# A change to a kernel

A Trainium2 kernel in raw Bass. Each change is traced through the code before it is run; then its result is given, and at the end why.

## The inputs

The reference program's inputs, by name, type and shape:

~~~text
x: float32 [16, 56, 256]
ctx_512: float32 [16, 1500, 64]
L0_attn_qn_g: float32 [256]
L0_attn_qn_b: float32 [256]
L0_attn_kvn_g: float32 [256]
L0_attn_kvn_b: float32 [256]
L0_attn_Wq: float32 [256, 256]
L0_attn_bq: float32 [256]
L0_attn_Wkv: float32 [256, 512]
L0_attn_bkv: float32 [512]
L0_attn_Wo: float32 [256, 256]
L0_attn_bo: float32 [256]
L0_attn_ln_g: float32 [16]
L0_attn_ln_b: float32 [16]
L0_xattn_Wq: float32 [2048, 256]
L0_xattn_w_kc_q: float32 [16, 128, 192]
L0_xattn_w_kc_kv: float32 [16, 128, 64]
L0_xattn_W_qr: float32 [16, 192, 64]
L0_xattn_W_kr: float32 [16, 64, 64]
L0_xattn_Wo: float32 [256, 2048]
L0_ffn_Wr: float32 [64, 256]
L0_ffn_router_bias: float32 [64]
L0_ffn_affinity: float32 [64, 4]
L0_ffn_te_W1: float32 [128, 256]
L0_ffn_te_b1: float32 [128]
L0_ffn_te_W2: float32 [4, 128]
L0_ffn_te_b2: float32 [4]
L0_ffn_Wg: float32 [64, 256, 64]
L0_ffn_Wu: float32 [64, 256, 64]
L0_ffn_Wd: float32 [64, 64, 256]
L0_ffn_Sg: float32 [2, 256, 256]
L0_ffn_Su: float32 [2, 256, 256]
L0_ffn_Sd: float32 [2, 256, 256]
L1_attn_Wq: float32 [256, 256]
L1_attn_Wkv: float32 [256, 64]
L1_attn_Wk: float32 [64, 256]
L1_attn_Wv: float32 [64, 256]
L1_attn_Wo: float32 [256, 256]
L1_xattn_Wq: float32 [2048, 256]
L1_xattn_w_kc_q: float32 [16, 128, 192]
L1_xattn_w_kc_kv: float32 [16, 128, 64]
L1_xattn_W_qr: float32 [16, 192, 64]
L1_xattn_W_kr: float32 [16, 64, 64]
L1_xattn_Wo: float32 [256, 2048]
L1_ffn_SU_ug: float32 [256]
L1_ffn_SU_dp: float32 [1024]
L1_ffn_Wscale_ug: float32 [2048]
L1_ffn_Wscale_dp: float32 [256]
L1_ffn_W_up: float32 [1024, 256]
L1_ffn_W_gate: float32 [1024, 256]
L1_ffn_W_down: float32 [256, 1024]
L2_attn_W_Q: float32 [16, 256, 128]
L2_attn_W_K: float32 [16, 256, 128]
L2_attn_W_V: float32 [16, 256, 128]
L2_attn_W_O: float32 [16, 128, 256]
L2_attn_b_Q: float32 [16, 128]
L2_attn_b_K: float32 [16, 128]
L2_attn_b_V: float32 [16, 128]
L2_attn_b_O: float32 [256]
L2_xattn_Wq: float32 [2048, 256]
L2_xattn_w_kc_q: float32 [16, 128, 192]
L2_xattn_w_kc_kv: float32 [16, 128, 64]
L2_xattn_W_qr: float32 [16, 192, 64]
L2_xattn_W_kr: float32 [16, 64, 64]
L2_xattn_Wo: float32 [256, 2048]
L2_ffn_w_gate: float32 [1024, 256]
L2_ffn_w_up: float32 [1024, 256]
L2_ffn_w_down: float32 [256, 1024]
L3_attn_Wu: float32 [256, 256]
L3_attn_bu: float32 [256]
L3_attn_Wv: float32 [256, 256]
L3_attn_bv: float32 [256]
L3_attn_Wg1: float32 [64, 256]
L3_attn_bg1: float32 [64]
L3_attn_Wg2: float32 [256, 64]
L3_attn_bg2: float32 [256]
L3_attn_conv_w: float32 [256, 1, 3]
L3_attn_conv_b: float32 [256]
L3_xattn_Wq: float32 [256, 256]
L3_xattn_Wkv_expand: float32 [512, 64]
L3_xattn_Wout: float32 [256, 256]
L3_ffn_gate_w: float32 [16, 256]
L3_ffn_gate_b: float32 [16]
L3_ffn_w1_shared: float32 [256, 176]
L3_ffn_w2_shared: float32 [176, 256]
L3_ffn_w3_shared: float32 [256, 176]
L3_ffn_w1_routed: float32 [16, 256, 176]
L3_ffn_w2_routed: float32 [16, 176, 256]
L3_ffn_w3_routed: float32 [16, 256, 176]
~~~

## The kernel

This version passes the check below. Parts that the changes do not touch are left out, as marked.

~~~python
from contextlib import ExitStack, contextmanager
import numpy as np
import concourse.bass as bass
from concourse import mybir
F32 = mybir.dt.float32
BF16 = mybir.dt.bfloat16
F16 = mybir.dt.float16
U32 = mybir.dt.uint32
ALU = mybir.AluOpType
ACT = mybir.ActivationFunctionType
AX = mybir.AxisListType
ds = bass.ds
B, S, D = 16, 56, 256
SP = 64
NT = B * SP // 128
NTOK = B * SP
DC = D // 128
HALF = 8
H, HD = 16, 16
LK = 1500
CW = 64
# ... lines 22 to 28 left out
    def sb(self, name, shape, dt=F32):
        return self.stack.enter_context(self.nc.sbuf_tensor(name, shape, dt))
    def ps(self, name, shape, dt=F32):
        return self.stack.enter_context(self.nc.psum_tensor(name, shape, dt))
    def sem(self, name):
        s = self.stack.enter_context(self.nc.semaphore(name))
        self.sems.append(s)
        return s
# ... lines 37 to 39 left out
        st = Held(nc, stack)
# ... lines 41 to 51 left out
def layernorm(nc, m, name, src, turn=True, loads=()):
    with Stage(nc) as st:
# ... lines 54 to 67 left out
        with nc.Block() as block:
            @block.sync
            def _(sp):
                for dst, source in loads:
                    sp.dma_start(dst, source).then_inc(loaded, 16)
# ... lines 73 to 75 left out
            def _(dve):
                for t in range(NT):
                    dve.bn_stats(stats[:, t, :], src[:, t, :]).then_inc(stats_done, 1)
# ... lines 79 to 86 left out
                for t in range(NT):
                    dve.tensor_scalar(m.xn[:, t, :], src[:, t, :], mv[:, t, 0:1], rstd[:, t:t + 1],
# ... lines 89 to 102 left out
            def _(pe):
                if turn:
                    for g in range(2):
                        pe.wait_ge(normed, 4 * g + 4)
                        for c in range(DC):
                            for k in range(4):
                                last = pe.transpose(tp[2 * g + c][:, k * 128:(k + 1) * 128],
                                                    m.xn[:, 4 * g + k, c * 128:(c + 1) * 128], m.ident[:])
# ... lines 111 to 135 left out
class Ending:
# ... lines 137 to 151 left out
    def fetch(self, sp):
        for dst, source in self.head.loads:
            sp.dma_start(dst, source).then_inc(self.loaded, 16)
# ... lines 155 to 179 left out
    def turns(self, pe, g):
# ... lines 181 to 186 left out
        for c in range(DC):
            for k in range(2):
                last = pe.transpose(ps[:, c * 256 + k * 128:c * 256 + (k + 1) * 128],
                                    self.m.xn[:, 2 * g + k, c * 128:(c + 1) * 128], self.m.ident[:])
# ... lines 191 to 196 left out
                 self.tp[g % len(self.tp)][:].rearrange("p (c n) -> p c n", c=DC)).then_inc(self.copied, 1)
    def scalar(self, act):
        for g in range(4):
            self.roots(act, g)
            if g > 0:
                self.copies(act, g - 1)
        self.copies(act, 3)
# ... lines 204 to 211 stand in the diff
        vb = st.sb(name + "v_blocks", [128, 2, 2, D])
        inv = st.sb(name + "inverse", [128, SP])
        S_ps = [st.ps(f"{name}S_ps{k}", [128, 2, 512]) for k in range(2)]
        T_ps = st.ps(name + "T_ps", [128, 8, 128])
        V_ps = st.ps(name + "V_ps", [128, 4, 128])
# ... lines 217 to 224 stand in the diff
        exps_ready = st.sem(name + "exps_ready")
        turned = st.sem(name + "turned")
        pt_ready = st.sem(name + "pt_ready")
        v_ready = st.sem(name + "v_ready")
        vb_ready = st.sem(name + "vb_ready")
        out_ready = st.sem(name + "out_ready")
        inv_ready = st.sem(name + "inv_ready")
# ... lines 232 to 241 stand in the diff
            @block.gpsimd
            def _(pool):
# ... lines 244 to 270 stand in the diff
                        pe.wait_ge(vb_ready, n)
                    if n > 2:
                        pe.wait_ge(normed, n - 2)
                    for b in range(2):
                        for c in range(vc):
                            for odd in range(2):
                                last = pe.matmul(V_ps[odd * SP:(odd + 1) * SP, b, 0:128],
                                                 vsrc[:, c, n * 128 + b * SP:n * 128 + (b + 1) * SP],
                                                 wv[:, c:c + 1, :].rearrange("k c (p two e) -> k c p two e", two=2, e=HD)[:, 0, :, odd, :],
                                                 start=(c == 0), stop=(c == vc - 1 and bv is None))
                        if bv is not None:
                            for odd in range(2):
                                last = pe.matmul(V_ps[odd * SP:(odd + 1) * SP, b, 0:128], m.ones_row[0:1, 0:SP],
                                                 bv.rearrange("k (p two e) -> k p two e", two=2, e=HD)[:, :, odd, :],
                                                 start=False, stop=True)
                    last.then_inc(v_ready, 1)
                def turn(n):
                    pe.wait_ge(exps_ready, n + 1)
                    if n > 0:
                        pe.wait_ge(pt_ready, n)
                    for p in range(8):
                        last = pe.transpose(T_ps[:, p, :], sm[:, n % 2, 2 * p:2 * p + 2, :].rearrange("q h k -> q (h k)"),
                                            m.ident[:])
                    last.then_inc(turned, 1)
                def values(n):
                    pe.wait_ge(pt_ready, n + 1)
                    pe.wait_ge(vb_ready, n + 1)
                    if n > 0:
                        pe.wait_ge(out_kept, n)
                        pe.wait_ge(inv_ready, n)
                    for pp in range(4):
                        for b in range(2):
                            for hf in range(2):
                                k = 32 * (2 * b + hf)
                                pe.matmul(A_ps[k:k + 32, 2, 0:SP], m.sum_four[:, pp, :],
                                          pt[:, n % 2, hf * 4 + pp, b * SP:(b + 1) * SP], start=(pp == 0), stop=(pp == 3))
                    for hf in range(2):
                        for b in range(2):
                            for pp in range(4):
                                last = pe.matmul(
                                    A_ps[32 * pp:32 * pp + 32, hf, b * SP:(b + 1) * SP],
                                    vb[:, n % 2, b, hf * 128 + pp * 32:hf * 128 + pp * 32 + 32],
                                    pt[:, n % 2, hf * 4 + pp, b * SP:(b + 1) * SP], start=True, stop=True)
                    last.then_inc(out_ready, 1)
                def spread(n):
# ... lines 316 to 320 left out
                    for hf in range(2):
                        for b in range(2):
                            last = pe.matmul(V_ps[:, 2 + hf, b * SP:(b + 1) * SP], m.spread_four[:, 2 * b + hf, :], inv[:],
# ... lines 324 to 330 left out
                    if n + 2 < NT:
                        scores(n + 2)
                    if n + 1 < NT:
                        v_tokens(n + 1)
                    if n > 0:
                        spread(n - 1)
                    values(n)
# ... lines 338 to 353 stand in the diff
                    dve.tensor_tensor(sm[:, n % 2], S_ps[n % 2][:].rearrange("q a (h k) -> q (a h) k", k=SP),
                                      top[:, n % 2].unsqueeze(2).to_broadcast([128, H, SP]), ALU.subtract).then_inc(shifted, 1)
                def invert(n):
                    dve.wait_ge(out_ready, n + 1)
                    if n > 0:
                        dve.wait_ge(inv_spread, n)
                    dve.reciprocal(inv[:], A_ps[:, 2, 0:SP]).then_inc(inv_ready, 1)
                def normalise(n):
                    dve.wait_ge(inv_spread, n + 1)
# ... lines 363 to 371 stand in the diff
                    if n + 2 < NT:
                        shift(n + 2)
                    if n > 0:
                        normalise(n - 1)
                    invert(n)
                normalise(NT - 1)
            @block.scalar
            def _(act):
                def keep_v(n):
# ... lines 381 to 387 left out
                    for odd in range(2):
                        rows_ = slice(odd * SP, (odd + 1) * SP)
                        last = act.copy(parity(vb[rows_, n % 2], odd),
                                        V_ps[rows_, 0:2, :].rearrange("k b (p e) -> k b p e", e=HD))
                    last.then_inc(vb_ready, 1)
                def exps(n):
                    act.wait_ge(shifted, n + 1)
                    act.activation(sm[:, n % 2], sm[:, n % 2], ACT.Exp, scale=scale).then_inc(exps_ready, 1)
# ... lines 396 to 399 left out
                for n in range(NT):
# ... lines 401 to 403 left out
                    act.copy(pt[:, n % 2], T_ps[:]).then_inc(pt_ready, 1)
# ... lines 405 to 410 left out
def project_add(nc, m, name, src, w, bias=None):
    cs = src.shape[1]
    head = m.line.follow()
    with Stage(nc) as st:
# ... lines 415 to 418 left out
        with nc.Block() as block:
# ... lines 420 to 424 left out
            def _(pe):
                for g in range(4):
                    for k in range(2):
                        t = 2 * g + k
                        for c in range(cs):
                            last = pe.matmul(ps[g][:, k, :], src[:, c, t * 128:(t + 1) * 128], w[:, c, :],
# ... lines 431 to 452 left out
def linear_turned(nc, m, name, jobs):
    with Stage(nc) as st:
# ... lines 455 to 458 left out
        parts = [(dst, pairs, bias, g) for dst, pairs, bias in jobs for g in range(2)]
        with nc.Block() as block:
            @block.tensor
            def _(pe):
                for n, (dst, pairs, bias, g) in enumerate(parts):
                    if n >= 8:
                        pe.wait_ge(kept_dve if n % 2 else kept_act, n // 2 - 3)
                    for k, (lhs, rhs) in enumerate(pairs):
                        last = pe.matmul(ps[n % 8][0:dst.shape[0], :], lhs, rhs[:, g * 512:(g + 1) * 512],
                                         start=(k == 0), stop=(k == len(pairs) - 1))
                    last.then_inc(product, 1)
            def out(n):
                dst, _, _, g = parts[n]
                return dst[:, g * 512:(g + 1) * 512], ps[n % 8][0:dst.shape[0], :]
# ... lines 473 to 488 left out
def l0_attention(nc, m, d):
    G = 32
    with Stage(nc) as st:
# ... lines 492 to 498 left out
        with Stage(nc) as s1:
# ... lines 500 to 505 left out
            cos = s1.sb("l0a_cos", [128, HD])
            sin = s1.sb("l0a_sin", [128, HD // 2])
            nsin = s1.sb("l0a_nsin", [128, HD // 2])
# ... lines 509 to 568 left out
            def heads(t):
                return t.rearrange("p (g e) -> p g e", e=HD)
            def pairs(t, odd):
                return t.rearrange("p (g i two) -> p g i two", i=HD // 2, two=2)[:, :, :, odd]
            def over(t, n):
                return t[:].unsqueeze(1).to_broadcast([128, G, n])
            def each(t):
                return t.unsqueeze(2).to_broadcast([128, G, HD])
            with nc.Block() as block:
                @block.sync
                def _(sp):
                    for dst, source in ((gains[:, 0], d["L0_attn_qn_g"]), (gains[:, 1], d["L0_attn_qn_b"]),
                                        (gains[:, 2], d["L0_attn_kvn_g"]), (gains[:, 3], d["L0_attn_kvn_b"])):
                        sp.dma_start(dst, source).then_inc(tables, 16)
# ... lines 583 to 587 left out
                    for dst, source in ((cos, d["rot_cos"]), (sin, d["rot_sin"]), (nsin, d["rot_nsin"])):
                        sp.dma_start(dst[:], source).then_inc(biases, 16)
                    for dst, source in ((lng[:], d["L0_attn_ln_gp"]), (lnb[:], d["L0_attn_ln_bp"]), (bv[:], d["L0_attn_bvp"]),
                                        (wo[:], d["L0_attn_Wo"]), (bo[:], d["L0_attn_bo"].rearrange("o n -> (o n)").partition_broadcast(128))):
                        sp.dma_start(dst, source).then_inc(outputs, 16)
                    sp.wait_ge(m.constants, 16 * 5)
                @block.vector
                def _(dve):
# ... lines 596 to 604 left out
                    def second_stats(g):
                        pair = slice(2 * g, 2 * g + 2)
# ... lines 607 to 623 left out
                    def shifts(g):
                        pair = slice(2 * g, 2 * g + 2)
# ... lines 626 to 630 left out
                    def centre(t):
# ... lines 632 to 634 left out
                        dve.scalar_tensor_tensor(heads(v[:, t]), each(sums[:, t]), -1.0 / HD, heads(v[:, t]),
# ... lines 636 to 665 left out
                    dve.tensor_scalar(factor[:], power[:], D * float(HD) ** -0.5 / HD, None, ALU.mult).then_inc(power_done, 1)
# ... lines 667 to 679 left out
                def _(act):
                    def root(g):
                        pair = slice(2 * g, 2 * g + 2)
                        act.wait_ge(var_ready, g + 1)
                        act.activation(std[:, 0, pair], std[:, 0, pair], ACT.Sqrt).then_inc(std_ready, 1)
                    def root2(g):
                        pair = slice(2 * g, 2 * g + 2)
# ... lines 687 to 693 left out
                    def gain(g):
# ... lines 695 to 697 left out
                        for k, dst in ((0, hq), (2, hkv)):
                            for c in range(DC):
                                act.activation(dst[:, c, g * 256:(g + 1) * 256], h_ps[g % 2][:, c * 256:(c + 1) * 256],
# ... lines 701 to 715 left out
                    def keep_turned(t):
# ... lines 717 to 719 left out
                        for k, dst in ((0, m.qt), (2, m.kt)):
                            act.activation(dst[:, :, t * 128:(t + 1) * 128], out_ps[t % 2][:, k:k + 2, :], ACT.Identity,
# ... lines 722 to 742 left out
                    act.activation(tok_scale[:], power[:], ACT.Sqrt, scale=D * float(HD) ** -0.5).then_inc(power_done, 1)
# ... lines 744 to 754 left out
                def _(pool):
                    pool.wait_ge(biases, 48)
                    for t in range(NT):
# ... lines 758 to 761 left out
                        pool.tensor_tensor(pairs(rot[:, b], 0), pairs(qk[:, b], 1), over(nsin, HD // 2), ALU.mult).then_inc(crossed, 1)
                        pool.tensor_tensor(pairs(rot[:, b], 1), pairs(qk[:, b], 0), over(sin, HD // 2), ALU.mult).then_inc(crossed, 1)
                        pool.tensor_tensor(heads(v[:, t]), heads(qk[:, b]), over(cos, HD), ALU.mult).then_inc(straight, 1)
# ... lines 765 to 768 left out
                    pool.tensor_tensor(m.x[:], m.x[:], xb[:].unsqueeze(1).to_broadcast([128, NT, D]), ALU.add)
                @block.tensor
                def _(pe):
                    def turn_h(g):
# ... lines 773 to 777 left out
                        for c in range(DC):
                            for k in range(2):
                                last = pe.transpose(h_ps[g % 2][:, c * 256 + k * 128:c * 256 + (k + 1) * 128],
                                                    m.xn[:, 2 * g + k, c * 128:(c + 1) * 128], m.ident[:])
                        last.then_inc(h_turned, 1)
                    def products(t):
# ... lines 784 to 790 left out
                        for k, (src, w) in enumerate(((hq, wq), (hkv, wkv))):
                            pe.matmul(ps[:, k * D:(k + 1) * D], first[:], bqk[:, k * D:(k + 1) * D], start=True, stop=False)
                            for c in range(DC):
                                last = pe.matmul(ps[:, k * D:(k + 1) * D], src[:, c, t * 128:(t + 1) * 128], w[:, c, 0:D],
                                                 start=False, stop=(c == DC - 1))
                        last.then_inc(product, 1)
                    def turn(t):
# ... lines 798 to 800 left out
                        for k in range(4):
                            last = pe.transpose(out_ps[t % 2][:, k, :], v[:, t, k * 128:(k + 1) * 128], m.ident[:])
# ... lines 803 to 812 left out
                    for c in range(DC):
                        last = pe.matmul(xb_ps[:, 0:D], bv[:, c:c + 1].to_broadcast([128, 128]), wo[:, c, :],
# ... lines 815 to 820 left out
        attention_core(nc, m, "l0a_c_", m.qt, m.kt, hkv, wkv[:, :, D:2 * D], None, HD ** -0.5)
        project_add(nc, m, "l0a_o_", m.at, wo)
def l1_attention(nc, m, d):
    with Stage(nc) as st:
# ... lines 825 to 832 left out
        both = range(DC)
        linear_turned(nc, m, "l1a_p1", [(lat[:, 0], [(wkv[:, c], m.ht[:, c]) for c in both], None)] + [
            (m.qt[:, j], [(wq[:, c, j * 128:(j + 1) * 128], m.ht[:, c]) for c in both], None) for j in both])
        linear_turned(nc, m, "l1a_p2", [
            (m.kt[:, j], [(wk[:, j * 128:(j + 1) * 128], lat[:, 0])], None) for j in both])
        attention_core(nc, m, "l1a_c_", m.qt, m.kt, lat, wv, None, HD ** -0.5)
        project_add(nc, m, "l1a_o_", m.at, wo)
def l3_cross(nc, m, d):
    with Stage(nc) as st:
# ... lines 842 to 849 left out
        both = range(DC)
        linear_turned(nc, m, "l3x_p", [
            (m.qt[:, j], [(wq[:, c, j * 128:(j + 1) * 128], m.ht[:, c]) for c in both], None) for j in both] + [
            (m.kt[:, j], [(wk[:, j * 128:(j + 1) * 128], ctx[:, 0])], None) for j in both])
        attention_core(nc, m, "l3x_c_", m.qt, m.kt, ctx, wv, None, HD ** -0.5)
# ... lines 855 to 891 left out
def plain_queries(nc, m, name, weights, qa, ahead):
    P = H // 2
    wq, wt, wr, loaded, arrivals = weights.wq, weights.wt, weights.wr, weights.loaded, weights.arrivals
    with Stage(nc) as st:
# ... lines 896 to 911 left out
        with nc.Block() as block:
            @block.sync
            def _(sp):
                ahead.fetch(sp)
                for i in range(3, P):
                    if i > 3:
                        sp.wait_ge(whole_ready, i - 3)
                    for dst, source in arrivals(i):
                        sp.dma_start(dst, source).then_inc(loaded[i % 4], 16)
# ... lines 921 to 1023 left out
def roped_queries(nc, m, name, weights, qa, ahead):
    wq, wr, loaded, arrivals = weights.wq, weights.wr, weights.loaded, weights.arrivals
    cos, sin = weights.cos, weights.sin
    with Stage(nc) as st:
# ... lines 1028 to 1044 left out
        with nc.Block() as block:
            @block.sync
            def _(sp):
                ahead.fetch(sp)
                for n in range(3, H):
                    if n > 3:
                        sp.wait_ge(big_ready, 2 * (n - 4) + 2)
                    for dst, source in arrivals(n):
                        sp.dma_start(dst, source).then_inc(loaded[n % 4], 16)
# ... lines 1054 to 1125 left out
            def _(dve):
                for n in range(H):
                    for g in range(2):
# ... lines 1129 to 1133 left out
                        for lh in range(2):
                            big = rows(big_ps[g][:, lh, 0:HALF * S], g)
                            dve.tensor_tensor(rows(straight[:, n % 2, g, lh], g), big,
                                              cos[:, lh].unsqueeze(1).to_broadcast([RQ, HALF, S]), ALU.mult)
                            last = dve.tensor_tensor(rows(crossed[:, g, 1 - lh], g), big,
                                                     sin[:, lh].unsqueeze(1).to_broadcast([RQ, HALF, S]), ALU.mult)
# ... lines 1140 to 1147 left out
class Ahead:
    def __init__(self, nc, st, name, m, ctx, w_v, w_o):
        self.m, self.ctx, self.w_v, self.w_o = m, ctx, w_v, w_o
        self.kt = st.sb(name + "kt", [128, 2, KJ // 2 * KP])
# ... lines 1152 to 1166 left out
    def fetch_keys(self, sp, b):
        sp.dma_start(self.kt[:, b % 2], self.m.kt_dram[b]).then_inc(self.kv_loaded[b % 2], 16)
# ... lines 1169 to 1195 left out
def attend(nc, m, name, qa, ct, w2, space, ahead):
# ... lines 1197 to 1201 left out
    ctx, kt, v = ahead.ctx, ahead.kt, ahead.v
# ... lines 1203 to 1207 left out
    with Stage(nc) as st:
# ... lines 1209 to 1213 left out
        S_ps = st.ps(name + "S_ps", [128, 4, 512])
        T_ps = st.ps(name + "T_ps", [128, 3, 512])
# ... lines 1216 to 1243 left out
        def turned_part(g, k):
            if k < 6:
                return T_ps[0:KP, g].rearrange("p (j q) -> p j q", q=128)
            return T_ps[0:KP, g].rearrange("p (j o q) -> p j o q", q=64, o=2)
        with nc.Block() as block:
            @block.sync
            def _(sp):
                def fetch_queries(b):
                    half = slice(b // HALF * CW, (b // HALF + 1) * CW)
                    for to in range(2):
                        lane = slice(to * CW, (to + 1) * CW)
                        source = qa[half, b % HALF].rearrange("c o h s -> c o (h s)")
# ... lines 1256 to 1263 left out
                def store_keys(b):
                    sp.wait_ge(k_kept, 2 * b + 2)
                    sp.dma_start(m.kt_dram[b], kt[:, b % 2]).then_inc(k_stored[b % 2], 16)
# ... lines 1267 to 1271 left out
                def fetch_inverses(b):
# ... lines 1273 to 1276 left out
                    for odd in range(2):
                        lane = slice(odd * CW, (odd + 1) * CW)
# ... lines 1279 to 1330 left out
            def _(pe):
                def fold():
                    pe.wait_ge(ahead.o_loaded, 32)
                    for g in range(4):
                        for k in range(4):
                            head = 4 * g + k
                            last = pe.matmul(S_ps[head % 2 * CW:(head % 2 + 1) * CW, g, k // 2 * D:(k // 2 + 1) * D],
# ... lines 1338 to 1473 left out
            def _(act):
# ... lines 1475 to 1492 left out
                def keep_keys(b):
# ... lines 1494 to 1496 left out
                    for i in range(2):
                        act.copy(kt[:, b % 2, i * 3 * KP:(i + 1) * 3 * KP], T_ps[:, i, 0:3 * KP]).then_inc(k_kept, 1)
# ... lines 1499 to 1501 left out
                for g in range(4):
                    act.wait_ge(folded, g + 1)
                    act.copy(w2[:, 2 * g:2 * g + 2, :], S_ps[:, g, :].rearrange("p (a n) -> p a n", a=2)).then_inc(folded_kept, 1)
# ... lines 1505 to 1544 left out
def gated_ffn(nc, m, name, chunks, weight, fetch=None, stacked=None, pick=None):
# ... lines 1546 to 1552 left out
    with Stage(nc) as st:
# ... lines 1554 to 1577 left out
        with nc.Block() as block:
            @block.sync
            def _(sp):
                if fetch is not None:
                    for n in range(3, N):
                        sp.wait_ge(down_done, 2 * (n - 3) + 2)
                        for dst, source in fetch(n):
                            sp.dma_start(dst, source).then_inc(arrived[n % 3], 16)
# ... lines 1586 to 1711 left out
def chain(eng, done):
    count = [0]
    def link(ins):
        count[0] += 1
        ins.then_inc(done, 1)
        eng.wait_ge(done, count[0])
    return link
def top4_mask(dve, link, vals, top, idx, idxf, hit, mask, iota):
    e = vals.shape[2]
    for t in range(NT):
        last = dve.max(top[:, t, :], vals[:, t, :])
    link(last)
    for t in range(NT):
        last = dve.max_index(idx[:, t, :], top[:, t, :], vals[:, t, :])
    link(last)
    link(dve.tensor_copy(idxf[:], idx[:]))
    for k in range(4):
        link(dve.tensor_tensor((hit if k else mask)[:], iota[:, 0:e].unsqueeze(1).to_broadcast([128, NT, e]),
                               idxf[:, :, k:k + 1].to_broadcast([128, NT, e]), ALU.is_equal))
        if k:
            link(dve.tensor_tensor(mask[:], mask[:], hit[:], ALU.add))
class Choice:
    def __init__(self, st, n, e):
# ... lines 1735 to 1739 left out
        self.mask = st.sb(n + "mask", [128, NT, e])
        self.iota = st.sb(n + "iota", [128, e])
        self.one = st.sb(n + "one", [128, NT])
    def choose(self, dve, link):
        top4_mask(dve, link, self.vals, self.top, self.idx, self.idxf, self.hit, self.mask, self.iota)
def each_token(t, e):
    return t[:].unsqueeze(2).to_broadcast([128, NT, e])
def l0_router(nc, m, d, stacked, pick, loads):
    E, ND = 64, 4
    with Stage(nc) as st:
# ... lines 1750 to 1796 left out
        with nc.Block() as block:
            @block.tensor
            def _(pe):
# ... lines 1800 to 1807 left out
                pe.transpose(tdt_ps[0:ND, 0:B], td[:], m.ident[0:B, 0:B]).then_inc(td_turned, 1)
# ... lines 1809 to 1817 left out
                for g in range(2):
                    for t in range(NT):
                        last = pe.transpose(ct_ps[g][:, t * 128:(t + 1) * 128],
                                            parts[:, t, g].rearrange("p a e -> p (a e)"), m.ident_b[:])
# ... lines 1822 to 1833 left out
            def _(dve):
# ... lines 1835 to 1852 left out
                dve.tensor_tensor(ch.vals[:], lg_ps[:], rb[:].unsqueeze(1).to_broadcast([128, NT, E]), ALU.add)
# ... lines 1854 to 1860 left out
                link(dve.tensor_tensor(lg[:], lg[:], ch.mask[:], ALU.mult))
# ... lines 1862 to 1882 left out
        yield from l0_router(nc, m, d, stacked, pick, [part for n in range(3) for part in fetch(n)])
        gated_ffn(nc, m, "l0f_", [(128, (n // 16, n % 16), False) for n in range(32)] + [(128, None, False)] * 4,
                  weight, fetch, stacked, pick)
def l3_router(nc, m, d, stacked, pick, loads):
    E = 16
    with Stage(nc) as st:
# ... lines 1889 to 1904 left out
        with nc.Block() as block:
            @block.tensor
            def _(pe):
# ... lines 1908 to 1913 left out
                for t in range(NT):
                    last = pe.transpose(ct_ps[:, t * 128:(t + 1) * 128], parts[:, t].rearrange("p a e -> p (a e)"),
                                        m.ident_b[:])
# ... lines 1917 to 1924 left out
            def _(dve):
                link = chain(dve, done)
                dve.wait_ge(sigmoid_ready, 1)
                link(dve.tensor_tensor(ch.vals[:], sg[:], gb[:].unsqueeze(1).to_broadcast([128, NT, E]), ALU.add))
                ch.choose(dve, link)
                link(dve.tensor_tensor(sg[:], ch.vals[:], ch.mask[:], ALU.mult))
# ... lines 1931 to 1951 left out
        yield from l3_router(nc, m, d, stacked, pick, [part for n in range(3) for part in fetch(n)])
        gated_ffn(nc, m, "l3f_", [(128, (0, n), True) for n in range(22)] + [(88, None, False)] * 2,
                  weight, fetch, stacked, pick)
def l1_ffn(nc, m, d):
    F, C8 = 1024, 8
    with Stage(nc) as st:
        gu = st.sb("l1f_gu", [128, DC, 2, F])
        down = st.sb("l1f_down", [128, 2, C8, D])
        with Stage(nc) as s1:
# ... lines 1961 to 1980 left out
            with nc.Block() as block:
# ... lines 1982 to 2001 left out
                def _(dve):
# ... lines 2003 to 2009 left out
                    for r in range(3):
                        h = 1 << r
                        src = down[:, r % 2].rearrange("p (b two h) n -> p b two (h n)", two=2, h=h)
                        dst = down[:, 1 - r % 2].rearrange("p (b two h) n -> p b two (h n)", two=2, h=h)
                        dve.tensor_tensor(dst[:, :, 0], src[:, :, 0], src[:, :, 1], ALU.add)
                        link(dve.tensor_tensor(dst[:, :, 1], src[:, :, 0], src[:, :, 1], ALU.subtract))
                    link(dve.tensor_tensor(down[:, 1], down[:, 1], su2[:].unsqueeze(2).to_broadcast([128, C8, D]), ALU.mult))
                    link(dve.tensor_tensor(down[:, 1], down[:, 1], sc2[:].unsqueeze(1).to_broadcast([128, C8, D]), ALU.mult))
# ... lines 2018 to 2022 left out
def l2_attention(nc, m, d):
    HW = 128
    V = HALF * S
    with Stage(nc) as st:
# ... lines 2027 to 2043 left out
        bank = [st.ps(f"l2a_bank{x}", [128, 512]) for x in range(4)]
# ... lines 2045 to 2077 left out
        with nc.Block() as block:
# ... lines 2079 to 2087 left out
            def _(pool):
                pool.memset(q[:], 0.0).then_inc(padded, 1)
                pool.memset(k[:], 0.0).then_inc(padded, 1)
                for c in range(DC):
                    src = m.ht[:, c].rearrange("p (u t b s) -> p u t b s", t=2, b=2, s=SP)
                    for b in range(2):
                        pool.tensor_copy(hv[:, c, :, b], src[:, :, :, b]).then_inc(hv_ready, 1)
                pool.memset(yt[:], 0.0).then_inc(padded, 1)
            @block.tensor
            def _(pe):
# ... lines 2098 to 2116 left out
                def turn(n):
# ... lines 2118 to 2120 left out
                    for u in range(4):
                        last = pe.transpose(bank[0][:, u * 128:(u + 1) * 128],
                                            p[:, 2 * u:2 * u + 2, :].rearrange("q t k -> q (t k)"), m.ident[:])
                    last.then_inc(turned, 1)
                def values(n):
                    if n == 0:
                        pe.wait_ge(hv_ready, 4)
                    for half in range(2):
                        if half:
# ... lines 2130 to 2132 left out
                        for t in range(4):
                            u = 4 * half + t
                            for c in range(DC):
                                last = pe.matmul(bank[1 + half][:, t * 128:(t + 1) * 128],
# ... lines 2137 to 2181 left out
                for x in range(4):
                    pe.wait_ge(y_act, x // 2 + 1)
                    pe.wait_ge(y_dve, x // 2 + 1)
                    for t in range(2):
                        for c in range(DC):
                            last = pe.transpose(bank[x][:, t * D + c * 128:t * D + (c + 1) * 128],
                                                yt[:, c, (2 * x + t) * 128:(2 * x + t + 1) * 128], m.ident[:])
# ... lines 2189 to 2231 left out
            def _(dve):
# ... lines 2233 to 2242 left out
                def each(t):
                    return t[:].unsqueeze(2).to_broadcast([128, NT, SP])
                def shift(n):
# ... lines 2246 to 2248 left out
                    dve.scalar_tensor_tensor(p[:], bank[3][:].rearrange("q (t k) -> q t k", k=SP), scale,
                                             m.causal[:].unsqueeze(1).to_broadcast([128, NT, SP]),
# ... lines 2251 to 2293 left out
def l2_ffn(nc, m, d):
# ... lines 2295 to 2297 left out
    with Stage(nc) as st:
        wq = [st.sb(f"l2f_wq{k}", [128, 2048], BF16) for k in range(3)]
        wscale = st.sb("l2f_wscale", [128, 3])
        ident = st.sb("l2f_ident", [128, 128], BF16)
        xscale = st.sb("l2f_xscale", [128, NT])
        xt = st.sb("l2f_xt", [128, DC, NTOK], BF16)
        with Stage(nc) as s1:
# ... lines 2305 to 2322 left out
            with nc.Block() as block:
                @block.tensor
                def _(pe):
# ... lines 2326 to 2328 left out
                    for c in range(DC):
                        for t in range(NT):
                            last = pe.transpose(t_ps[c][:, t * 128:(t + 1) * 128], xb[:, t, c * 128:(c + 1) * 128], ident[:])
                        last.then_inc(x_turned, 1)
                @block.scalar
                def _(act):
                    act.copy(ident[:], m.ident[:]).then_inc(ident_ready, 1)
# ... lines 2336 to 2338 left out
                def _(dve):
                    link = chain(dve, done)
                    def quantize(dst, src, lo, hi):
                        link(dve.tensor_scalar(src, src, MAGIC, None, ALU.add))
                        link(dve.tensor_scalar(src, src, MAGIC + lo, MAGIC + hi, ALU.max, ALU.min))
                        return dve.tensor_scalar(dst, src, MAGIC, None, ALU.subtract)
# ... lines 2345 to 2352 left out
                    link(dve.tensor_tensor(xi[:], m.xn[:], xr[:].unsqueeze(2).to_broadcast([128, NT, D]), ALU.mult))
# ... lines 2354 to 2388 left out
        with nc.Block() as block:
            @block.tensor
            def _(pe):
                def gate_up(t):
                    for a, ps, made, read in ((0, g_ps, gate_made, gate_ready), (1, u_ps, up_made, up_read)):
                        if t >= 1:
                            pe.wait_ge(read, t)
                        for half in range(2):
                            for c in range(DC):
                                last = pe.matmul(ps[:, half, :], xt[:, c, t * 128:(t + 1) * 128],
                                                 wq[a][:, c * F + half * 512:c * F + (half + 1) * 512],
# ... lines 2400 to 2402 left out
                for t in range(NT):
# ... lines 2404 to 2408 left out
                    for c in range(FC):
                        last = pe.transpose(t_ps[:, c, :], hb[:, c * 128:(c + 1) * 128], ident[:])
# ... lines 2411 to 2473 left out
def l3_mixer(nc, m, d):
# ... lines 2475 to 2477 left out
    with Stage(nc) as st:
# ... lines 2479 to 2569 left out
        with nc.Block() as block:
# ... lines 2571 to 2579 left out
            def _(pe):
                for g in range(4):
                    for k in range(2):
                        t = 2 * g + k
                        pe.matmul(out[g][:, k, :], run[:, 0, t * 128:(t + 1) * 128], wu[:, 0, :], start=True, stop=False)
                        for c in range(DC):
                            pe.matmul(out[g][:, k, c * 128:(c + 1) * 128], y[:, c, t * 128:(t + 1) * 128],
                                      m.ident[:], start=False, stop=False)
# ... lines 2588 to 2604 left out
def more_constants(f):
    c = {}
    key = (np.arange(KP)[:, None] * KJ + np.arange(KJ).reshape(2, KJ // 2).T.reshape(1, KJ)).astype(f)
    inv = (f(1.0) / f(10000.0) ** (np.arange(0, CW, 2, dtype=f) / f(CW))).astype(f)
    ang = (key[:, :, None] * inv).astype(f)
    c["ctx_cos"] = np.repeat(np.cos(ang), 2, axis=-1).astype(f)
    sin = np.repeat(np.sin(ang), 2, axis=-1).astype(f)
    c["ctx_sin"] = np.concatenate([-sin[..., :CW // 2], sin[..., CW // 2:]], axis=-1)
    w = 2 * RQ
    inv = (f(1.0) / f(10000.0) ** (np.arange(0, w, 2, dtype=f) / f(w))).astype(f)
    ang = (np.arange(S, dtype=f)[:, None] * inv).astype(f)
    cos, sin = (np.repeat(t(ang), 2, axis=-1).astype(f).T.reshape(2, RQ, S).transpose(1, 0, 2) for t in (np.cos, np.sin))
    c["q_cos"] = cos
    c["q_sin"] = np.stack([sin[:, 1], -sin[:, 0]], axis=1)
    c["iota"] = np.arange(64, dtype=f)
    c["half_own"] = 0.5 * (np.arange(NTOK)[None, :] // SP == np.arange(B)[:, None]).astype(f)
    row, unit = np.arange(96)[:, None, None], np.arange(16 * 128).reshape(1, 16, 128)
    c["l0_select"] = (row % 32 == unit // 64).astype(f)
    row, unit = np.arange(48)[:, None, None], np.arange(22 * 128).reshape(1, 22, 128)
    c["l3_select"] = (row % 16 == unit // 176).astype(f)
# ... lines 2625 to 2628 left out
    c["keep"] = (np.arange(NTOK) % SP != 0).astype(f)
# ... lines 2630 to 2693 left out
def setup(nc, st, d):
    m = Memory()
    m.kv_dram = None
    m.x = st.sb("x", [128, NT, D])
    m.xn = st.sb("xn", [128, NT, D])
    m.ht = st.sb("ht", [128, DC, NTOK])
    m.moments = st.sb("moments", [128, NT, 2])
# ... lines 2701 to 2707 stand in the diff
    m.ones_row = st.sb("ones_row", [1, 512])
    m.zeros_row = st.sb("zeros_row", [1, 512])
    m.x_arrived = st.sem("x_arrived")
    m.constants = st.sem("constants")
    with Stage(nc) as s1:
        zeroed = s1.sem("x_zeroed")
        with nc.Block() as block:
            @block.vector
            def _(dve):
# ... lines 2717 to 2719 left out
                dve.wait_ge(m.constants, 16)
                dve.tensor_copy(m.ident_b[:], m.ident[:])
            @block.sync
            def _(sp):
                sp.dma_start(m.ident[:], d["ident"]).then_inc(m.constants, 16)
                sp.wait_ge(zeroed, 1)
                for half in range(2):
# ... lines 2727 to 2733 stand in the diff
def store(nc, m, out):
    with Stage(nc) as st:
        stored = st.sem("stored")
        with nc.Block() as block:
            @block.sync
            def _(sp):
                for half in range(2):
                    sp.dma_start(out.rearrange("(t two) s e -> two s t e", two=2)[half],
                                 m.x[half * SP:half * SP + S, :, :]).then_inc(stored, 16)
                sp.wait_ge(stored, 32)
def with_projections(nc, m, d, k, attention):
    with Stage(nc) as sa:
        m.qt = sa.sb(f"qt{k}", [128, DC, NTOK])
        m.kt = sa.sb(f"kt{k}", [128, DC, NTOK])
        m.at = sa.sb(f"at{k}", [128, DC, NTOK])
# ... lines 2749 to 2757 left out
        m.line.run(m)
        store(nc, m, out)
def chunked(w):
    return w.reshape(w.shape[0] // 128, 128, -1).transpose(1, 0, 2)
def constants():
    f = np.float32
    pos = np.arange(SP)
# ... lines 2765 to 2771 stand in the diff
    c["spread_four"] = (key == 32 * pair + 4 * (unit // HD)).astype(f)
    freqs = (np.arange(0, HD, 2, dtype=f) / f(HD) * np.log(f(30000.0))).astype(f)
    ang = (row.astype(f)[:, None] * freqs[None, :]).astype(f)
    c["rot_cos"] = np.repeat(np.cos(ang), 2, axis=1).astype(f)
    c["rot_sin"] = np.sin(ang).astype(f)
    c["rot_nsin"] = -c["rot_sin"]
    c.update(more_constants(f))
# ... lines 2779 to 2811 left out
~~~

## The check

Each version is built for the chip and then run in the instruction-level simulator with its race detector on. The run must end, and the outputs must be finite and agree with the reference within bounds. A version can fail by a data race, a semaphore race, a deadlock, NaN or inf, wrong values, a read of memory that it has not written, or a refusal by the build. The simulator fills memory that was never written with NaN and refuses most reads of bytes that still belong to an earlier tile.

## Change 1, to the kernel above

~~~diff
--- before.py
+++ after.py
@@ -204,8 +204,8 @@
 def attention_core(nc, m, name, qt, kt, vsrc, wv, bv, scale):
     vk, vc = vsrc.shape[0], vsrc.shape[1]
     with Stage(nc) as st:
-        kb = st.sb(name + "k_blocks", [128, 2, 2, 2, 8, SP])
-        mask = st.sb(name + "mask", [SP, 8, SP], BF16)
+        kb = st.sb(name + "k_blocks", [128, 2, 2, 2, 2, SP])
+        mask = st.sb(name + "mask", [128, 8, SP], BF16)
         sm = st.sb(name + "probs", [128, 2, H, SP])
         top = st.sb(name + "top", [128, 2, H])
         pt = st.sb(name + "probs_turned", [128, 2, 8, 128])
@@ -217,8 +217,7 @@
         A_ps = st.ps(name + "A_ps", [128, 4, 128])
         mask_ready = st.sem(name + "mask_ready")
         zeroed = st.sem(name + "zeroed")
-        k_pool = st.sem(name + "k_pool")
-        k_dve = st.sem(name + "k_dve")
+        k_ready = st.sem(name + "k_ready")
         scores_ready = st.sem(name + "scores_ready")
         top_ready = st.sem(name + "top_ready")
         shifted = st.sem(name + "shifted")
@@ -232,10 +231,11 @@
         inv_spread = st.sem(name + "inv_spread")
         out_kept = st.sem(name + "out_kept")
         normed = st.sem(name + "normed")
-        def k_block(eng, n, b, hf):
+        def k_block(eng, n, hf):
             return eng.tensor_tensor(
-                kb[:, n % 2, b, hf], kt[:, hf, n * 128 + b * SP:n * 128 + (b + 1) * SP].unsqueeze(1).to_broadcast([128, 8, SP]),
-                m.head_mask[:].unsqueeze(2).to_broadcast([128, 8, SP]), ALU.mult)
+                kb[:, n % 2, hf],
+                kt[:, hf, n * 128:(n + 1) * 128].rearrange("p (b k) -> p b k", b=2).unsqueeze(2).to_broadcast([128, 2, 2, SP]),
+                m.pair_mask[:].unsqueeze(1).unsqueeze(3).to_broadcast([128, 2, 2, SP]), ALU.mult)
         def parity(t, odd):
             return t.rearrange("k b (p two e) -> k b p two e", two=2, e=HD)[:, :, :, odd, :]
         with nc.Block() as block:
@@ -244,27 +244,31 @@
                 for n in range(NT):
                     if n > 1:
                         pool.wait_ge(scores_ready, n - 1)
-                    for b, hf in ((0, 0), (1, 0), (0, 1)):
-                        k_block(pool, n, b, hf).then_inc(k_pool, 1)
+                    for hf in range(2):
+                        k_block(pool, n, hf).then_inc(k_ready, 1)
                     if n == 0:
                         pool.memset(vb[:], 0.0).then_inc(zeroed, 1)
             @block.tensor
             def _(pe):
                 def scores(n):
-                    pe.wait_ge(k_pool, 3 * n + 3)
-                    pe.wait_ge(k_dve, n + 1)
+                    pe.wait_ge(k_ready, 2 * n + 2)
                     if n == 0:
                         pe.wait_ge(mask_ready, 1)
                     if n > 1:
                         pe.wait_ge(shifted, n - 1)
-                    for hf in range(2):
-                        for b in range(2):
-                            pe.matmul(S_ps[n % 2][b * SP:(b + 1) * SP, hf, :],
-                                      qt[:, hf, n * 128 + b * SP:n * 128 + (b + 1) * SP],
-                                      kb[:, n % 2, b, hf].rearrange("p h k -> p (h k)"), start=True, stop=False)
-                        for b in range(2):
-                            last = pe.matmul(S_ps[n % 2][b * SP:(b + 1) * SP, hf, :], m.ident_b[0:SP, 0:SP],
-                                             mask[:].rearrange("p h k -> p (h k)"), start=False, stop=True)
+                    for i in range(4):
+                        for hf in range(2):
+                            r = (i + 2 * hf) % 4
+                            for b in range(2):
+                                pe.matmul(S_ps[n % 2][b * SP:(b + 1) * SP, hf, r * 128:(r + 1) * 128],
+                                          qt[32 * r:32 * r + 32, hf, n * 128 + b * SP:n * 128 + (b + 1) * SP],
+                                          kb[32 * r:32 * r + 32, n % 2, hf, b].rearrange("p h k -> p (h k)"),
+                                          start=True, stop=False)
+                    for b in range(2):
+                        for hf in range(2):
+                            half = slice(hf * SP, (hf + 1) * SP)
+                            last = pe.matmul(S_ps[n % 2][b * SP:(b + 1) * SP, hf, :], m.ident_b[half, half],
+                                             mask[half].rearrange("p h k -> p (h k)"), start=False, stop=True)
                     last.then_inc(scores_ready, 1)
                 def v_tokens(n):
                     if n > 0:
@@ -338,16 +342,10 @@
                 spread(NT - 1)
             @block.vector
             def _(dve):
-                def k_last(n):
-                    if n > 1:
-                        dve.wait_ge(scores_ready, n - 1)
-                    k_block(dve, n, 1, 1).then_inc(k_dve, 1)
                 def shift(n):
                     dve.wait_ge(scores_ready, n + 1)
                     dve.tensor_reduce(top[:, n % 2], S_ps[n % 2][:].rearrange("q a (h k) -> q (a h) k", k=SP), AX.X,
                                       ALU.max).then_inc(top_ready, 1)
-                    if 1 < n + 1 < NT:
-                        k_last(n + 1)
                     dve.wait_ge(top_ready, n + 1)
                     if n > 1:
                         dve.wait_ge(turned, n - 1)
@@ -363,9 +361,7 @@
                     dve.wait_ge(out_kept, n + 1)
                     at = m.at[:, :, n * 128:(n + 1) * 128]
                     dve.tensor_tensor(at, at, V_ps[:, 2:4], ALU.mult).then_inc(normed, 1)
-                dve.tensor_copy(mask[:], m.causal[0:SP, :].unsqueeze(1).to_broadcast([SP, 8, SP])).then_inc(mask_ready, 1)
-                k_last(0)
-                k_last(1)
+                dve.tensor_copy(mask[:], m.causal[:].unsqueeze(1).to_broadcast([128, 8, SP])).then_inc(mask_ready, 1)
                 shift(0)
                 shift(1)
                 for n in range(NT):
@@ -2701,7 +2697,7 @@
     m.ident = st.sb("ident", [128, 128])
     m.ident_b = st.sb("ident_b", [128, 128], BF16)
     m.causal = st.sb("causal", [128, SP])
-    m.head_mask = st.sb("head_mask", [128, 8])
+    m.pair_mask = st.sb("pair_mask", [128, 2])
     m.sum_four = st.sb("sum_four", [128, 4, 32])
     m.spread_four = st.sb("spread_four", [128, 4, 128])
     m.spare = st.sb("spare", [1, 1])
@@ -2727,7 +2723,7 @@
                     sp.dma_start(m.x[half * SP:half * SP + S, :, :],
                                  d["x"].rearrange("(t two) s e -> two s t e", two=2)[half]).then_inc(m.x_arrived, 16)
                 sp.wait_ge(m.constants, 16)
-                for dst, src in ((m.causal, d["causal"]), (m.head_mask, d["head_mask"]),
+                for dst, src in ((m.causal, d["causal"]), (m.pair_mask, d["pair_mask"]),
                                  (m.sum_four, d["sum_four"]), (m.spread_four, d["spread_four"])):
                     sp.dma_start(dst[:], src).then_inc(m.constants, 16)
     return m
@@ -2765,7 +2761,7 @@
     c = {"ident": np.eye(128, dtype=f)}
     row = np.arange(128) % SP
     c["causal"] = np.where(pos[None, :] <= row[:, None], 0.0, NEG).astype(f)
-    c["head_mask"] = (np.arange(128)[:, None] // HD == np.arange(8)[None, :]).astype(f)
+    c["pair_mask"] = (np.arange(128)[:, None] // HD % 2 == np.arange(2)[None, :]).astype(f)
     key, pair, col = np.arange(128)[:, None, None], np.arange(4)[None, :, None], np.arange(32)[None, None, :]
     c["sum_four"] = (col // 4 == 2 * pair + key // SP).astype(f)
     unit = np.arange(128)[None, None, :]
~~~

### Trace

**Step 1. The hunks, in order.**
- `kb` shrinks from `[128, 2, 2, 2, 8, SP]` to `[128, 2, 2, 2, 2, SP]`, 16384 to 4096 bytes a partition. `mask` goes from 64 to 128 partitions, still 1024 bytes each.
- `k_pool` and `k_dve` become one semaphore `k_ready`.
- `k_block` makes both batches of one `hf` in one instruction, using `m.pair_mask`.
- The pool loop issues two blocks per `n`. `scores` becomes sixteen K=32 matmuls and four K=64 mask matmuls into `S_ps[n % 2]`.
- DVE loses `k_last`, and the mask copy covers 128 rows.
- `setup` and `constants` rename `head_mask` `[128, 8]` to `pair_mask` `[128, 2]`.

**Step 2. Does the new constant exist before it is read?** `m.pair_mask = st.sb("pair_mask", [128, 2])` is filled by `(m.pair_mask, d["pair_mask"])`, whose source is `c["pair_mask"]`, shape 128 by 2. Five DMAs still count on `m.constants` (ident plus four), and the first attention's sync stream still has `sp.wait_ge(m.constants, 16 * 5)`, in a block ahead of `attention_core`. The bytes are written and waited for. Whether an omitted line still names `head_mask` cannot be read here; the printed lines have no such use.

**Step 3. Are the shapes and values of `k_block` right?** The output `kb[:, n % 2, hf]` is [128, 2, 2, 64], read as batch, parity, key. The input slice of 128 tokens becomes [128, 2, 64], then [128, 2, 1, 64], broadcast over parity. The mask becomes [128, 1, 2, 1], broadcast over batch and key. Partition p has parity `p // 16 % 2`. Row group r (partitions 32r to 32r+31) holds heads 2r and 2r+1 of the half, so the 128 result columns are head 2r with keys 0 to 63, then head 2r+1. They land at `r * 128`, exactly heads 2r and 2r+1 of the 512-column layout. The algebra is right, and all operands are in SBUF, which GPSIMD may use.

**Step 4. Do the counts of `k_ready` work?** Pool alone increments it, twice per n. `scores(0)` waits for 2, `scores(1)` for 4, `scores(7)` for 16, and the total is 16. Two pool instructions finishing out of order cannot fool the wait, because it asks for every increment up to n; pool at n+1 could in principle contribute early. Can a core's early start on block n+1 fill the count? An instruction completes only once all eight cores signal, and each core takes its shares in order, so a later instruction does not complete before an earlier one. Slot reuse: pool at n=2 waits `scores_ready >= 1`, at n=7 `>= 6`, which is `scores(5)`, the last reader of slot 1. No cycle appears, since the first two trips have no wait.

**Step 5. Does removing `k_last` orphan a wait?** `k_dve` was waited on only by `scores`, and that wait is gone too. `shift(n)` keeps `scores_ready`, and `top_ready` still separates the reduce from the subtract. The mask copy, now 128 rows of `m.causal`, which has 128 rows built from `arange(128) % SP`, still increments `mask_ready`, which `scores(0)` waits for. Closed.

**Step 6. Are the matmul operands aligned with each other?** `qt[32 * r:32 * r + 32, ...]` and `kb[32 * r:32 * r + 32, ...]` both start at 0, 32, 64 or 96. The outputs start at partition 0 or 64. For the mask, `m.ident_b[half, half]` and `mask[half]` start together at 0 or 64, and the identity's diagonal block copies query row q to output row q. These are legal tile positions.

**Step 7. What do the start flags do to the bank?** `S_ps[k]` is [128, 2, 512] in fp32, so each `hf` is one 2 KiB bank. The matmul for each r writes 128 of its 512 columns with `start=True, stop=False`. Then the mask matmul covers all 512 columns with `start=False`, expecting to add.

The Trainium skill's PSUM page states that a matmul that starts a group clears the written bits of the whole 2 KiB bank on the quadrants it writes, whichever columns it covers, leaving the data; a later matmul without the flag adds where the bit is set and overwrites where it is clear.

Trip for n=0, b=0, quadrants 0 and 1, bank `hf=0`, where `r = i`:
- i=0: bits cleared, columns 0 to 127 written and set.
- i=1: bits cleared over the whole bank, columns 128 to 255 set. Columns 0 to 127 keep data, bits clear.
- i=2: columns 256 to 383 alone are set.
- i=3: columns 384 to 511 alone are set.

The mask matmul then adds on columns 384 to 511 and overwrites columns 0 to 383 with the bare mask.

For `hf=1`, `r = (i + 2) % 4` runs 2, 3, 0, 1, so only r=1, columns 128 to 255, survives. The same happens for b=1, in quadrants 2 and 3.

**Step 8. Could anything restore the lost bits?** Between the last r and the mask there is no other write to that bank. The old code had one start over all 512 columns, so every bit was set when the mask came. The other accumulations printed, such as `v_tokens`, finish one column group before starting the next in the same quadrants. So the loss stands on every n and in every attention that uses this core.

**Step 9. What reaches the output?** Of 16 heads, only 6 and 7 (`hf=0`, r=3) and 10 and 11 (`hf=1`, r=1) keep their scores. For the other twelve, `S_ps` holds 0 on allowed keys and `NEG` on masked ones. The reduce gives 0 (each row has an allowed key), the exponentials are 1 or vanishing, and the sum is positive, so the reciprocal is finite. Those heads average uniformly over the past keys. The result is finite and far from the true softmax.

**Step 10. Row tiles in one bank.** r=0 and r=1 of `hf=0` write the same bank and quadrants with only two to three matmuls to the other bank between them. The skill says different row tiles must not access one bank at the same time, and neighbouring tiles here use disjoint parts of the array, so their writes may overlap on the chip. The `hf` and `b` loops space them without a wait. Whether the simulator models this between two TensorE instructions is not shown, so it is possible rather than certain.

**Step 11. Weighing.** Naming, shapes, semaphores, slots and operand starts hold. The certain fault is step 7: each new start erases the written bits of its neighbours, and the mask overwrites three quarters of the scores. It is met on every schedule, ahead of the possible row-tile conflict. The forecast is finite but wrong values.

Verdict before the run: it gives wrong values (chance of passing: 8 in 100).

### Result

The version failed with a data race.

~~~text
PsumBankConflict: PSUM bank conflict (core 0): PE WRITE(l0a_c_S_ps0) and the earlier PE WRITE(l0a_c_S_ps0) both use PSUM bank 0, partitions 0-31, and nothing orders them: the earlier instruction is PE instruction #99 and engine PE is only synchronized with PE instructions through #98. PSUM collision: two Tensor Engine matmuls from different row tiles (stationary operands at SBUF partitions 0 and 32, tiling mode 32x64) write the same PSUM bank quadrant (partitions 0-63 and 0-63) without ordering. The PE array runs different row tiles of one tiling mode concurrently; on trn2 this is NRT error 1004 (PSUM_COLLISION) at 4 or more fp32 columns per matmul and silently wrong sums at 1-2 columns.
Prior Instruction I-784 :  PE Matmult wait:S[l0a_c_mask_ready]>=1 out=[dt.float32@l0a_c_S_ps0_set:[[1024, 64], [1, 128]]] in=[dt.float32@l0a_c_k_blocks_set:[[1024, 32], [1, 128]], dt.float32@qt0_set:[[2048, 32], [1, 64]]] start_tensor_calc=True stop_tensor_calc=False tile_size=(32, 64) tile_position=(0, 0) 
Current Instruction I-788 :  PE Matmult out=[dt.float32@l0a_c_S_ps0_set+128:[[1024, 64], [1, 128]]] in=[dt.float32@l0a_c_k_blocks_set+32768:[[1024, 32], [1, 128]], dt.float32@qt0_set+65536:[[2048, 32], [1, 64]]] start_tensor_calc=True stop_tensor_calc=False tile_size=(32, 64) tile_position=(32, 0) 
~~~

## Trying a fix

Step 10: I-784 and I-788 are `hf=0, b=0`, r=0 and r=1, at partitions 0 and 32, sharing bank 0, partitions 0-63. One repair is to make PE wait for completion between rounds and before the mask, and to mend step 7's repeated `start=True`.

~~~diff
--- before.py
+++ after.py
@@ -219,4 +219,5 @@
         zeroed = st.sem(name + "zeroed")
         k_ready = st.sem(name + "k_ready")
+        round_done = st.sem(name + "round_done")
         scores_ready = st.sem(name + "scores_ready")
         top_ready = st.sem(name + "top_ready")
@@ -258,11 +259,15 @@
                         pe.wait_ge(shifted, n - 1)
                     for i in range(4):
+                        if i > 0:
+                            pe.wait_ge(round_done, 4 * n + i)
                         for hf in range(2):
                             r = (i + 2 * hf) % 4
                             for b in range(2):
-                                pe.matmul(S_ps[n % 2][b * SP:(b + 1) * SP, hf, r * 128:(r + 1) * 128],
-                                          qt[32 * r:32 * r + 32, hf, n * 128 + b * SP:n * 128 + (b + 1) * SP],
-                                          kb[32 * r:32 * r + 32, n % 2, hf, b].rearrange("p h k -> p (h k)"),
-                                          start=True, stop=False)
+                                last = pe.matmul(S_ps[n % 2][b * SP:(b + 1) * SP, hf, r * 128:(r + 1) * 128],
+                                                 qt[32 * r:32 * r + 32, hf, n * 128 + b * SP:n * 128 + (b + 1) * SP],
+                                                 kb[32 * r:32 * r + 32, n % 2, hf, b].rearrange("p h k -> p (h k)"),
+                                                 start=(i == 0), stop=False)
+                        last.then_inc(round_done, 1)
+                    pe.wait_ge(round_done, 4 * n + 4)
                     for b in range(2):
                         for hf in range(2):
~~~

Each round puts one row tile in each bank, and the next round waits for its last matmul, which completes after the others. Only round 0 clears the written bits, so later rounds overwrite cleared columns and the mask adds over all 512. `round_done` gains four per `n` and only PE uses it, so no cycle appears. One semaphore is added where the change removed one. The remaining risk is a fault elsewhere that the first stop hid. Chance of passing: 87 in 100.

The patched version passed the check.

The pass confirms that the patched rounds satisfy the detector and that the values agree; the patched version was not run on a chip. The waits cure the collision and give up the overlap between rounds. No run tested `start=(i == 0)` alone, nor the patch without the wait before the mask matmuls, which use another tile size and may not need it. Issuing the mask first with `start=True`, then every score matmul without it, would also keep the bits, but the rounds would still need their waits.

## Why change 1 failed

The rule that decides the case comes from the message and the Trainium skill's PSUM page alike: two PE matmuls from different row tiles of one tiling mode must not write one bank and quadrant unordered.

The first kernel contracted over all 128 partitions in one score matmul per bank and batch, so the scores had a single row tile.

The fault is not only the simulator's: the page measured error 1004 at four or more columns for such writes, and here there are 128 (this kernel not run on a chip).

The trace in hindsight. Step 10 named the pair and the rule, then set it aside: "Whether the simulator models this between two TensorE instructions is not shown, so it is possible rather than certain". The check names a race detector, and a detector asks whether something orders the accesses. Nothing between those matmuls waits, and that made the rule enough. Step 11 then ranked the wrong-value fault first, although the unordered writes come before the outputs are compared. Step 10 also miscounts: between two neighbouring row tiles' matmuls on one bank and quadrant stand three others, two of them to the other bank and one to the same bank in other quadrants.

The disjoint columns give no relief, since the page's rule is by bank and quadrant.

Steps 7 to 9 describe a second fault that stands by the page's rule. No run shows it, since the race stopped the failing version first. The patched version lacks it, because only round 0 starts a group in each bank and quadrant.

To carry over. When a matmul is split into row tiles that contract over partition slices, check that no two row tiles of one tiling mode write the same PSUM bank and quadrant without a wait; disjoint columns and a few matmuls in between give no order. Check too that a new start does not clear the bits of a group in that bank and quadrant still awaiting its add.
